# A change to a kernel

A Trainium2 kernel in raw Bass. Each change is traced through the code before it is run; then its result is given, and at the end why.

## The inputs

From the reference program:

~~~python
kernel_name = 'mk_gps_d2_gnn_r8_18c931'
~~~

The reference program's inputs, by name, type and shape:

~~~text
x: float32 [6250, 256]
src: int32 [100000]
dst: int32 [100000]
edge_weight: float32 [100000]
L0_gnn_W_l: float32 [256, 256]
L0_gnn_b_l: float32 [256]
L0_gnn_W_r: float32 [256, 256]
L0_gnn_b_r: float32 [256]
L0_gnn_att: float32 [8, 32]
L0_gnn_bias: float32 [256]
L0_mix_Wq: float32 [256, 256]
L0_mix_bq: float32 [256]
L0_mix_Wk: float32 [256, 256]
L0_mix_bk: float32 [256]
L0_mix_Wv: float32 [256, 256]
L0_mix_bv: float32 [256]
L0_mix_Wfc: float32 [256, 256]
L0_mix_bfc: float32 [256]
L0_ffn_Wg: float32 [256, 8]
L0_ffn_bg: float32 [8]
L0_ffn_W1: float32 [8, 256, 512]
L0_ffn_b1: float32 [8, 512]
L0_ffn_W2: float32 [8, 512, 256]
L0_ffn_b2: float32 [8, 256]
L1_gnn_W1: float32 [256, 64]
L1_gnn_b1: float32 [64]
L1_gnn_W2: float32 [64, 256]
L1_gnn_b2: float32 [256]
L1_mix_w_qkv: float32 [256, 768]
L1_mix_b_qkv: float32 [768]
L1_mix_kln_g: float32 [32]
L1_mix_kln_b: float32 [32]
L1_mix_vln_g: float32 [32]
L1_mix_vln_b: float32 [32]
L1_mix_w1: float32 [256, 256]
L1_mix_b1: float32 [256]
L1_mix_w2: float32 [256, 256]
L1_mix_b2: float32 [256]
L1_ffn_gate_w: float32 [256, 8]
L1_ffn_gate_b: float32 [8]
L1_ffn_w1: float32 [8, 256, 1024]
L1_ffn_b1: float32 [8, 1024]
L1_ffn_w2: float32 [8, 1024, 256]
L1_ffn_b2: float32 [8, 256]
~~~

## The kernel

This version passes the check below. Parts that the changes do not touch are left out, as marked.

~~~python
from contextlib import ExitStack
import numpy as np
import concourse.bass as bass
from concourse import mybir
ALU = mybir.AluOpType
ACT = mybir.ActivationFunctionType
AX = mybir.AxisListType
F32 = mybir.dt.float32
BF16 = mybir.dt.bfloat16
I32 = mybir.dt.int32
U32 = mybir.dt.uint32
U8 = mybir.dt.uint8
P = 128
N = 6250
D = 256
# ... lines 16 to 44 left out
NE = 8
# ... lines 46 to 49 left out
F1 = 1024
CAP = -(-5 * N // (4 * NE))
CT = (CAP + P - 1) // P
# ... lines 53 to 83 left out
    last = min(n for _, _, n in stages) // unroll
# ... lines 85 to 95 left out
def at_least(k, n):
    return not isinstance(k, int) or k >= n
# ... lines 98 to 106 left out
def edge_steps(nc, m, a):
    with ExitStack() as ctx:
        def sb(name, shape, dt=F32):
            return ctx.enter_context(nc.sbuf_tensor("es_" + name, shape, dt))
        def ps(name):
            return ctx.enter_context(nc.psum_tensor("es_" + name, [P, 512], F32))
# ... lines 113 to 162 left out
        with nc.Block(no_gpsimd_drain=True) as block:
            @block.sync
            def _(sp):
                tiles = a["dst"][0:(NT - 1) * P].rearrange("(t e) -> e t", e=P)
                sp.dma_start(ends[:, 0, 0:NT - 1], tiles[0:1, :], allow_slow_non_contiguous=True).then_inc(endsin, 16)
                sp.dma_start(ends[:, 1, 0:NT - 1], tiles[P - 1:P, :], allow_slow_non_contiguous=True).then_inc(endsin, 16)
# ... lines 169 to 181 left out
                sp.dma_start(m.btab_d.rearrange("(j p) -> p j", p=P), bint[:, :], allow_slow_non_contiguous=True).then_inc(stored, 16)
                sp.wait_ge(planned, 3)
                sp.dma_start(m.ptab_d.rearrange("(j p) -> p j", p=P), pint[:, :], allow_slow_non_contiguous=True).then_inc(stored, 16)
                sp.wait_ge(planned, 4)
                sp.dma_start(m.stab_d.rearrange("(j p) -> p j", p=P), sint[:, :], allow_slow_non_contiguous=True).then_inc(stored, 16)
                sp.wait_ge(planned, 5)
                sp.dma_start(m.need_d.rearrange("(j p) -> p j", p=P), nint[:, :], allow_slow_non_contiguous=True).then_inc(stored, 16)
# ... lines 189 to 387 left out
def projection_weights(nc, m, ctx):
    def sb(name, shape):
        return ctx.enter_context(nc.sbuf_tensor("pn_" + name, shape, F32))
    m.flb = ctx.enter_context(nc.sbuf_tensor("es_flb", [P, SJ, P], BF16))
    m.projections = (sb("wl", [P, KC, LW]), sb("wr", [P, KC, LW]), sb("wlt", [P, KC, D]), sb("wrt", [P, KC, D]),
                     sb("bl", [P, LW]), sb("br", [P, LW]), sb("bcol", [P, 2, KC]), sb("attc", [P, KC]))
def load_projections(act, m, a):
# ... lines 395 to 398 left out
    for out, w in ((bl[:, 0:D], "L0_gnn_b_l"), (br[:, 0:D], "L0_gnn_b_r")):
        act.dma_start(out, a[w].partition_broadcast(P)).then_inc(m.weighted, 16)
    for out, w in ((bcol[:, 0, :], "L0_gnn_b_l"), (bcol[:, 1, :], "L0_gnn_b_r")):
        act.dma_start(out, a[w].rearrange("(c p) -> p c", p=P), allow_slow_non_contiguous=True).then_inc(m.weighted, 16)
    act.dma_start(attc[:, :], a["L0_gnn_att"].rearrange("h c -> (h c)").rearrange("(c p) -> p c", p=P), allow_slow_non_contiguous=True).then_inc(m.weighted, 16)
def project_nodes(nc, m, a):
    with ExitStack() as ctx:
        def sb(name, shape, dt=F32):
            return ctx.enter_context(nc.sbuf_tensor("pn_" + name, shape, dt))
# ... lines 408 to 419 left out
        bank = [ctx.enter_context(nc.psum_tensor(f"pn_bank{i}", [P, 512], F32)) for i in range(8)]
# ... lines 421 to 427 left out
        with nc.Block() as block:
            @block.sync
            def _(sp):
# ... lines 431 to 435 left out
                sp.dma_start(m.need, ends_of_groups, allow_slow_non_contiguous=True).then_inc(m.stored, 16)
# ... lines 437 to 565 left out
def score_edges(nc, m, a):
    with ExitStack() as ctx:
        def sb(name, shape, dt=F32):
            return ctx.enter_context(nc.sbuf_tensor("se_" + name, shape, dt))
        def ps(name, shape, dt=F32):
            return ctx.enter_context(nc.psum_tensor("se_" + name, shape, dt))
# ... lines 572 to 589 left out
        with nc.Block() as block:
# ... lines 591 to 605 left out
            def _(sp):
                def load_locals(h, u, r):
# ... lines 608 to 612 left out
                    sp.dma_start(dlb[:, u // 2, :], m.dlr_d[bass.ds(g * GS, GS), :].rearrange("k e -> (k e)").partition_broadcast(P))\
# ... lines 614 to 689 left out
            def _(act):
                act.dma_start(attb[:, :], a["L0_gnn_att"].rearrange("h c -> (h c)").partition_broadcast(P)).then_inc(s["att_in"], 16)
# ... lines 692 to 702 left out
                for g in range(CH + late):
                    spread(g, g % 2, g // 2)
                    if g >= late:
                        c = g - late
                        act.dma_start(key[c * H:(c + 1) * H, :], kd[c].partition_broadcast(H)).then_inc(s["keys"], 16)
# ... lines 708 to 728 left out
def normalise_edges(nc, m, a):
    with ExitStack() as ctx:
        def sb(name, shape, dt=F32):
            return ctx.enter_context(nc.sbuf_tensor("ne_" + name, shape, dt))
        cols, carry, fix = sb("cols", [P, 4]), sb("carry", [P, 2]), sb("fix", [P, 4])
        rows = sb("rows", [1, 6, 2, P])
        bank = [ctx.enter_context(nc.psum_tensor(f"ne_bank{i}", [P, 512], F32)) for i in range(4)]
# ... lines 736 to 741 left out
        fold = [ctx.enter_context(nc.psum_tensor(f"ne_fold{i}", [P, 512], F32)) for i in range(4)]
# ... lines 743 to 749 left out
        with nc.Block() as block:
# ... lines 751 to 776 left out
            def _(sp):
# ... lines 778 to 781 left out
                sp.dma_start(bq[:, :], a["L0_mix_bq"].rearrange("(c p) -> p c", p=P), allow_slow_non_contiguous=True).then_inc(s["weights"], 16)
                sp.dma_start(m.fbias[:, :], a["L0_gnn_bias"].partition_broadcast(P)).then_inc(s["weights"], 16)
                sp.dma_start(bfc[:, :], a["L0_mix_bfc"].partition_broadcast(P)).then_inc(s["weights"], 16)
# ... lines 785 to 949 left out
def aggregate_edges(nc, m, a):
    with ExitStack() as ctx:
        def sb(name, shape, dt=F32):
            return ctx.enter_context(nc.sbuf_tensor("ae_" + name, shape, dt))
# ... lines 954 to 957 left out
        sums = ctx.enter_context(nc.psum_tensor("ae_sums", [P, BANKS, 512], F32))
# ... lines 959 to 1042 left out
def expert_weights0(nc, m, ctx):
    FC = F0 // P
    m.w1_0 = m.big0[:, 0:KC * NE * F0].rearrange("p (c n) -> p c n", c=KC)
    m.b1_0 = m.big0[:, KC * NE * F0:KC * NE * F0 + NE * FC]
    n = NS * H // (NE * D)
    rest = ctx.enter_context(nc.sbuf_tensor("w2_0", [P, FC - n, NE * D], F32))
    m.w2_0 = [m.ex[:, c * NE * D:(c + 1) * NE * D] for c in range(n)] + [rest[:, c, :] for c in range(FC - n)]
    m.b2_0 = ctx.enter_context(nc.sbuf_tensor("b2_0", [P, NE, D], F32))
# ... lines 1051 to 1055 left out
def attend_and_route0(nc, m, a):
    with ExitStack() as ctx:
        def sb(name, shape, dt=F32):
            return ctx.enter_context(nc.sbuf_tensor("ar_" + name, shape, dt))
# ... lines 1060 to 1078 left out
        bank = [ctx.enter_context(nc.psum_tensor(f"ar_bank{i}", [P, 512], F32)) for i in range(8)]
        s = {n: m.sem("ar_" + n) for n in ("weights masks sqrt chain mixed res_ready stat var std "
                                           "xn_ready xt_made xt_ready g_made g_back counted totals t_ready f_ready slots sent0 sent1 sent2 "
                                           "experts biases ended blanked").split()}
# ... lines 1083 to 1092 left out
        with nc.Block(no_gpsimd_drain=True) as block:
            @block.sync
            def _(sp):
                for k in range(NB):
# ... lines 1097 to 1101 left out
                    if k == 2:
                        sp.dma_start(wg[:, :, :], a["L0_ffn_Wg"].rearrange("(c p) n -> p c n", p=P)).then_inc(s["weights"], 16)
                        sp.dma_start(bg[:, :], a["L0_ffn_bg"].partition_broadcast(P)).then_inc(s["weights"], 16)
                sp.wait_ge(s["mixed"], NB)
                for e in range(NE):
                    sp.dma_start(m.b2_0[:, e, :], a["L0_ffn_b2"][e].partition_broadcast(P)).then_inc(s["biases"], 16)
# ... lines 1108 to 1116 left out
                sp.wait_ge(s["biases"], 16 * NE)
# ... lines 1118 to 1225 left out
                    V.tensor_tensor(both[:, :, :], mask1[:, :, :], mask2[:, :, :], ALU.add).then_inc(s["counted"], 1)
# ... lines 1227 to 1318 left out
            def _(act):
# ... lines 1320 to 1337 left out
                act.dma_start(m.b1_0, a["L0_ffn_b1"].rearrange("e (f p) -> p (e f)", p=P), allow_slow_non_contiguous=True)\
# ... lines 1339 to 1391 left out
def experts0(nc, m, a):
    with ExitStack() as ctx:
        def sb(name, shape, dt=F32):
            return ctx.enter_context(nc.sbuf_tensor("e0_" + name, shape, dt))
        FC = F0 // P
        w1, b1, w2, b2 = m.w1_0, m.b1_0, m.w2_0, m.b2_0
# ... lines 1398 to 1400 left out
        ht, y = sb("ht", [P, 2, FC, UN]), sb("y", [P, 2, 2, D])
        bank = [ctx.enter_context(nc.psum_tensor(f"e0_bank{i}", [P, 512], F32)) for i in range(8)]
# ... lines 1403 to 1408 left out
        with nc.Block(no_gpsimd_drain=True) as block:
# ... lines 1410 to 1421 left out
            def _(dve):
# ... lines 1423 to 1438 left out
                def bias2(j, u, r):
# ... lines 1440 to 1445 left out
                    V.tensor_tensor(y[:, u, :, :], y_ps[u][:, :].rearrange("p (t d) -> p t d", t=2),
                                    b2[:, bass.ds(e, 1), :].to_broadcast([P, 2, D]), ALU.add).then_inc(s["y_ready"], 1)
# ... lines 1448 to 1460 left out
            def _(act):
# ... lines 1462 to 1466 left out
                def gelu(j, u, r):
# ... lines 1468 to 1470 left out
                    for f in range(FC):
                        if f % 2 == 0:
                            act.wait_ge(s["h_made"], 2 * j + f // 2 + 1)
                        nc.scalar.activation(ht[:, u, f, :], hidden(u, f), ACT.Gelu, bias=b1[:, bass.ds(e * FC + f, 1)])\
# ... lines 1475 to 1477 left out
            def _(pe):
# ... lines 1479 to 1487 left out
                def up(j, u, r):
                    pe.wait_ge(s["w_ready"], j + 1)
                    pe.wait_ge(s["xt_ready"], j + 1)
                    if at_least(j, 2):
                        pe.wait_ge(s["ht_ready"], FC * (j - 1))
                    for f in range(FC):
# ... lines 1494 to 1499 left out
                def down(j, u, r):
# ... lines 1501 to 1503 left out
                    pe.wait_ge(s["ht_ready"], FC * (j + 1))
                    if at_least(j, 2):
                        pe.wait_ge(s["y_ready"], j - 1)
                    for t in range(2):
                        for c in range(FC):
                            last = nc.tensor.matmul(y_ps[u][:, t * D:(t + 1) * D], ht[:, u, c, t * P:(t + 1) * P], w2[c][:, bass.ds(e * D, D)],
                                                    start=(c == 0), stop=(c == FC - 1))
                    last.then_inc(s["y_made"], 1)
                pipeline(pe, T0, 2, (0, turn), (1, up), (2, down))
def combine_and_project(nc, m, a):
    with ExitStack() as ctx:
        def sb(name, shape, dt=F32):
            return ctx.enter_context(nc.sbuf_tensor("cp_" + name, shape, dt))
# ... lines 1517 to 1521 left out
        bank = [ctx.enter_context(nc.psum_tensor(f"cp_bank{i}", [P, 512], F32)) for i in range(6)]
# ... lines 1523 to 1630 left out
def convolve(nc, m, a, which):
    with ExitStack() as ctx:
        def sb(name, shape, dt=F32):
            return ctx.enter_context(nc.sbuf_tensor(f"v{which}_" + name, shape, dt))
        NR = NG // 2
        rows = m.big0[:, 2 * NB * MH:2 * NB * MH + RING * MH].rearrange("p (r n) -> p r n", n=MH)
        oh = sb("oh", [P, 2, GS, P])
        xt = sb("xt", [P, D])
        bank = [ctx.enter_context(nc.psum_tensor(f"v{which}_bank{i}", [P, 512], F32)) for i in range(8)]
        s = {n: m.sem(f"v{which}_" + n) for n in "in0 in1 tiles_in oh_ready summed added started xt_in weights".split()}
        landed = [s["in0"], s["in1"]]
        iota = bank[3 + which][:, 0:P]
        table = m.t_d.rearrange("b p n -> (b p) n")
        if which == 0:
            wkv, bkv = sb("wkv", [P, KC, 2, H, HC]), sb("bkv", [P, 2, H, HC])
            wmean, bmean = sb("wmean", [P, KC, 2, H]), sb("bmean", [P, 2, H])
            kvb, sq = sb("kvb", [P, 2, H, HC]), sb("sq", [P, 2, H, HC])
            var, std, rstd = sb("var", [P, 2, H]), sb("std", [P, 2, H]), sb("rstd", [P, 2, H])
            kn, vn = sb("kn", [P, KC, P + 1]), sb("vn", [P, D])
            b1row = sb("b1row", [P, MH])
            s.update({n: m.sem("v0_" + n) for n in ("chain centred kv_made kvb_ready squared summed16 var_ready std_ready rstd_ready "
                                                    "kn_ready kv_used scaled biased table stored sums_out").split()})
            mixed = s["kv_made"]
        else:
            w2, b2 = sb("w2", [P, KC, D]), sb("b2", [P, D])
            ht, xb = sb("ht", [P, KC, P]), sb("xb", [P, D])
            wqt, w1 = sb("wqt", [P, KC, D]), sb("w1", [P, KC, D])
            bq, b1 = sb("bq", [P, KC]), sb("b1", [P, KC])
            kg, kb = sb("kg", [P, HC]), sb("kb", [P, HC])
            vg, vb = sb("vg", [P, 1]), sb("vb", [P, 1])
            kvt, sk, kvw = sb("kvt", [P, KC, P]), sb("sk", [P, KC, P]), sb("kvw", [P, KC, D])
            t_ps, m2_ps = (bank[i][:, :].rearrange("p (c d) -> p c d", c=KC) for i in (5, 6))
            s.update({n: m.sem("v1_" + n) for n in ("ht_made ht_ready out_made xn_ready xb_ready mixed res_ready "
                                                    "fold_in chain kvt t_made t_back m2_made folded emptied later").split()})
            mixed = s["ht_made"]
        with nc.Block() as block:
            @block.gpsimd
            def _(pool):
                for g in range(TG):
                    if g >= 2:
                        pool.wait_ge(landed[g % 2], 16 * GS * (g // 2))
                        pool.sem_inc(s["tiles_in"], 1)
                    if g + NB // GS + 2 > RING // GS:
                        pool.wait_ge(s["summed"], g + NB // GS + 2 - RING // GS)
                    for t in range(g * GS, min((g + 1) * GS, NT)):
                        nc.gpsimd.indirect_dma_start(rows[:, t % RING, :], None, table,
                                                     bass.IndirectOffsetOnAxis(ap=m.srct[:, t:t + 1], axis=0)).then_inc(landed[g % 2], 16)
                for g in (TG - 2, TG - 1):
                    pool.wait_ge(landed[g % 2], 16 * (GS * (g // 2) + min(GS, NT - g * GS)))
                    pool.sem_inc(s["tiles_in"], 1)
            @block.sync
            def _(sp):
                if which == 0:
                    w = a["L1_mix_w_qkv"].rearrange("(c p) (h t d) -> c t p h d", p=P, h=H, t=3)
                    b = a["L1_mix_b_qkv"].rearrange("(h t d) -> t h d", h=H, t=3)
                    for t in range(2):
                        for c in range(KC):
                            sp.dma_start(wkv[:, c, t, :, :], w[c, 1 + t]).then_inc(s["weights"], 16)
                        sp.dma_start(bkv[:, t, :, :], b[1 + t].partition_broadcast(P)).then_inc(s["weights"], 16)
                    sp.dma_start(b1row[:, :], a["L1_gnn_b1"].partition_broadcast(P)).then_inc(s["weights"], 16)
                else:
                    for out, v in ((kg[:, :], a["L1_mix_kln_g"].partition_broadcast(P)), (kb[:, :], a["L1_mix_kln_b"].partition_broadcast(P)),
                                   (wqt[:, :, :], a["WqT1"].rearrange("(c p) n -> p c n", p=P)),
                                   (w1[:, :, :], a["L1_mix_w1"].rearrange("(c p) n -> p c n", p=P))):
                        sp.dma_start(out, v).then_inc(s["fold_in"], 16)
                    for h in range(P // HC):
                        o = slice(h * HC, (h + 1) * HC)
                        for out, v in ((vg, "L1_mix_vln_g"), (vb, "L1_mix_vln_b")):
                            sp.dma_start(out[o, :], a[v].rearrange("(p c) -> p c", c=1), allow_slow_non_contiguous=True).then_inc(s["fold_in"], 16)
                    sp.dma_start(b1[:, :], a["L1_mix_b1"].rearrange("(c p) -> p c", p=P), allow_slow_non_contiguous=True).then_inc(s["fold_in"], 16)
                    for h in range(H):
                        p0 = h * HC % P
                        sp.dma_start(bq[p0:p0 + HC, h * HC // P:h * HC // P + 1],
                                     a["L1_mix_b_qkv"][3 * h * HC:(3 * h + 1) * HC].rearrange("(p c) -> p c", c=1),
                                     allow_slow_non_contiguous=True).then_inc(s["fold_in"], 16)
                    sp.dma_start(w2[:, :, :], a["L1_mix_w2"].rearrange("(c p) n -> p c n", p=P)).then_inc(s["weights"], 16)
                    sp.dma_start(b2[:, :], a["L1_mix_b2"].partition_broadcast(P)).then_inc(s["weights"], 16)
                    sp.wait_ge(s["emptied"], 1)
                    sp.dma_start(m.last_w2[0:MH, :], a["L1_gnn_W2"]).then_inc(s["later"], 16)
# ... lines 1710 to 1722 stand in the diff
                        sp.dma_start(m.t_d[7 * c:7 * c + 7].rearrange("b p n -> p b n"), m.table[:, 7 * c:7 * c + 7, :]).then_inc(s["stored"], 16)
                    sp.wait_ge(s["stored"], 16 * (NB // 7))
            @block.vector
            def _(dve):
                V = nc.vector
                if which == 1:
                    V.memset(m.last_w2[:, :], 0.0).then_inc(s["emptied"], 1)
                V.tensor_copy(iota, m.iota[:, :]).then_inc(s["started"], 1)
                V.tensor_copy(m.agg[:, :, :], m.table[:, :, :]).then_inc(s["started"], 1)
                dve.wait_ge(s["started"], 2)
                if which == 0:
                    c = Chain(dve, s["chain"])
                    dve.wait_ge(s["weights"], 16 * (2 * (KC + 1) + 1))
                    for w, mean in [(wkv[:, q], wmean[:, q]) for q in range(KC)] + [(bkv, bmean)]:
                        for t in range(2):
                            c.did(V.tensor_reduce(mean[:, t, :], w[:, t, :, :], AX.X, ALU.add))
                            c.sync()
                            c.did(V.scalar_tensor_tensor(w[:, t, :, :], mean[:, t, :].unsqueeze(2).to_broadcast([P, H, HC]),
                                                         -1.0 / HC, w[:, t, :, :], ALU.mult, ALU.add))
                    c.sync()
                    V.memset(kn[:, :, P:P + 1], 1.0).then_inc(s["centred"], 1)
                def one_hot(g, u):
                    if at_least(g, 2):
                        dve.wait_ge(s["summed"], g - 1)
                    V.tensor_tensor(oh[:, u, :, :], iota.unsqueeze(1).to_broadcast([P, GS, P]),
                                    m.dl[:, bass.ds(g * GS, GS)].unsqueeze(2).to_broadcast([P, GS, P]),
                                    ALU.is_equal).then_inc(s["oh_ready"], 1)
                def add(g, u):
                    dve.wait_ge(s["summed"], g + 1)
                    blocks = blocks_of(nc, m, mybir.EngineType.DVE, g * GS, GS)
                    for k in range(GS):
                        t = g * GS + k
                        if at_least(t, 1):
                            dve.wait_ge(s["added"], t)
                        V.tensor_tensor(of_block(m.agg, blocks[k]), of_block(m.agg, blocks[k]), bank[u][:, k * MH:(k + 1) * MH],
                                        ALU.add).then_inc(s["added"], 1)
                def variance(k, u, r):
                    dve.wait_ge(s["squared"], k + 1)
                    V.tensor_reduce(var[:, :, :], sq[:, :, :, :], AX.X, ALU.add).then_inc(s["summed16"], 1)
                    dve.wait_ge(s["summed16"], k + 1)
                    if at_least(k, 1):
                        dve.wait_ge(s["std_ready"], k)
                    V.tensor_scalar(var[:, :, :], var[:, :, :], 1.0 / HC, EPS, ALU.mult, ALU.add).then_inc(s["var_ready"], 1)
                def scale(k, u, r):
                    dve.wait_ge(s["std_ready"], k + 1)
                    if at_least(k, 1):
                        dve.wait_ge(s["kv_used"], k)
                        dve.wait_ge(s["kn_ready"], 2 * k)
                    V.reciprocal(rstd[:, :, :], std[:, :, :]).then_inc(s["rstd_ready"], 1)
                    dve.wait_ge(s["rstd_ready"], k + 1)
                    wide = rstd[:, :, :].unsqueeze(3).to_broadcast([P, 2, H, HC])
                    V.tensor_tensor(kn[:, :, 0:P].rearrange("p c (h d) -> p c h d", d=HC),
                                    kvb[:, 0, :, :].rearrange("p (c h) d -> p c h d", c=KC),
                                    rstd[:, 0, :].rearrange("p (c h) -> p c h", c=KC).unsqueeze(3).to_broadcast([P, KC, H // KC, HC]),
                                    ALU.mult).then_inc(s["kn_ready"], 1)
                    V.tensor_tensor(vn[:, :].rearrange("p (h d) -> p h d", d=HC), kvb[:, 1, :, :], wide[:, 1],
                                    ALU.mult).then_inc(s["kn_ready"], 1)
                def add_bias(k, u, r):
                    dve.wait_ge(s["kv_made"], k + 1)
                    if at_least(k, 1):
                        dve.wait_ge(s["kn_ready"], 2 * k)
                    V.tensor_tensor(kvb[:, :, :, :].rearrange("p t h d -> p (t h d)"), bank[2][:, :],
                                    bkv[:, :, :, :].rearrange("p t h d -> p (t h d)"), ALU.add).then_inc(s["kvb_ready"], 1)
                def normalise(k, u, r):
                    if at_least(k, 1):
                        dve.wait_ge(s["res_ready"], k)
                    V.tensor_scalar(xb[:, :], of_block(m.acc, k)[:, 0:D], m.mean[:, bass.ds(k, 1)], m.rstd[:, bass.ds(k, 1)],
                                    ALU.subtract, ALU.mult).then_inc(s["xn_ready"], 1)
                    dve.wait_ge(s["xn_ready"], k + 1)
                    V.tensor_tensor(xb[:, :], xb[:, :], b2[:, :], ALU.add).then_inc(s["xb_ready"], 1)
                def finish(k, u, r):
                    dve.wait_ge(s["xb_ready"], k + 1)
                    dve.wait_ge(s["out_made"], k + 1)
                    V.tensor_tensor(xb[:, :], xb[:, :], bank[3][:, 0:D], ALU.add).then_inc(s["mixed"], 1)
                    dve.wait_ge(s["mixed"], k + 1)
                    res = of_block(m.acc, k)[:, 0:D]
                    V.tensor_tensor(res, res, xb[:, :], ALU.add).then_inc(s["res_ready"], 1)
# ... lines 1800 to 1815 left out
                def fold():
# ... lines 1817 to 1837 left out
                    V.tensor_tensor(m.c2[:, :], b1[:, :], bank[7][:, 0:KC], ALU.add).then_inc(s["folded"], 1)
# ... lines 1839 to 1945 left out
def finish_and_route1(nc, m, a):
    with ExitStack() as ctx:
        def sb(name, shape, dt=F32):
            return ctx.enter_context(nc.sbuf_tensor("fr_" + name, shape, dt))
# ... lines 1950 to 1963 left out
        bank = [ctx.enter_context(nc.psum_tensor(f"fr_bank{i}", [P, 512], F32)) for i in range(8)]
# ... lines 1965 to 1976 left out
        with nc.Block(no_gpsimd_drain=True) as block:
            @block.sync
            def _(sp):
                for g in range(NGR):
                    b0, b1 = G * g, min(G * g + G, NB - 1)
                    sp.wait_ge(s["res_ready"], G * (g + 1))
                    sp.dma_start(m.out[b0 * P:b1 * P, :].rearrange("(b p) d -> p b d", p=P), m.acc[:, b0:b1, 0:D]).then_inc(s["res_out"], 16)
# ... lines 1984 to 2152 left out
            def _(act):
                w1_, w2_ = weights1(m)
                loads = [(w1_[:, e, c, :], a["L1_ffn_w1"][e, c * P:(c + 1) * P, :]) for e in range(2) for c in range(KC)]
                loads += [(w2_[:, e, f, :], a["L1_ffn_w2"][e, f * P:(f + 1) * P, :]) for e in range(2) for f in range(F1 // P)]
# ... lines 2157 to 2192 left out
                            act.wait_ge(s["l_in"], g - 1)
                            nc.scalar.activation(gap[:, :, :], gap[:, :, :], ACT.Exp).then_inc(s["exped"], 1)
                    if g < NGR:
                        act.wait_ge(s["var"], g + 1)
                        nc.scalar.activation(m.tmp1[:, G * g:G * g + G], m.tmp0[:, G * g:G * g + G], ACT.Sqrt).then_inc(s["std"], 1)
                        normal(g)
                act.wait_ge(s["experts"], 16 * len(loads))
            @block.tensor
            def _(pe):
                def turn(k):
                    pe.wait_ge(s["u_ready"], k // G + 1)
                    if k >= 2:
                        pe.wait_ge(s["ut_ready"], k - 1)
                    nc.tensor.matmul(bank[k % 2][:, 0:P], us[:, k // G % 2, k % G, :], m.ident[:, :], start=True, stop=True).then_inc(s["ut_made"], 1)
                def project(k):
                    pe.wait_ge(s["ut_ready"], k + 1)
                    if k >= 2:
                        pe.wait_ge(s["res_ready"], k - 1)
                    nc.tensor.matmul(bank[2 + k % 2][:, 0:D], ut[:, k % 4, :], w2[:, :], start=True, stop=True).then_inc(s["made"], 1)
                def turn_normal(k):
                    if k >= 2:
                        pe.wait_ge(s["xt_ready"], k - 1)
                    if k % G == 0:
                        keep_warm(nc, bank[4 + k % 2][:, 0:D], m.ident[:, :], w2[:, :], 6)
                    pe.wait_ge(s["xn_ready"], k + 1)
                    for q in range(KC):
                        last = nc.tensor.transpose(bank[4 + k % 2][:, q * P:(q + 1) * P],
                                                   disp[k // G % DG][:, k % G, q * P:(q + 1) * P], m.ident[:, :])
                    last.then_inc(s["xt_made"], 1)
                def gate(k):
                    g, i = k // G, k % G
                    pe.wait_ge(s["xt_ready"], k + 1)
                    if i == 0 and g >= 1:
                        pe.wait_ge(s["g_back"], g)
                    for q in range(KC):
                        last = nc.tensor.matmul(gates(g)[:, i, :], xt[:, k % 4, q * P:(q + 1) * P], wg[:, q, :],
                                                start=(q == 0), stop=(q == KC - 1))
                    last.then_inc(s["g_made"], 1)
                pe.wait_ge(s["ones"], 2)
                for k in range(4):
                    turn(k)
                project(0)
                def rank(g):
                    pe.wait_ge(s["counted"], g + 1)
                    if g >= 2:
                        pe.wait_ge(s["slots"], g - 1)
                    flat = mask[:, :, :].rearrange("p b e -> p (b e)")
                    nc.tensor.matmul(ranks(g), tri[:, :], flat, start=True, stop=True)
                    nc.tensor.matmul(totals(g), m.ones[:, :], flat, start=True, stop=True).then_inc(s["totals"], 1)
                for g in range(NGR + 2):
                    for k in range(G * g, G * g + G):
                        if k + 4 < NB:
                            turn(k + 4)
                        if k + 1 < NB:
                            project(k + 1)
                        if 1 <= g <= NGR:
                            turn_normal(k - G)
                            if k > G * g:
                                gate(k - G - 1)
                        if g >= 2 and k % G == CHOSEN - 1:
                            rank(g - 2)
                    if 1 <= g <= NGR:
                        gate(G * g - 1)
def weights1(m):
    W, at = KC * F1, NB * MH
    return (m.big0[:, at:at + 2 * W].rearrange("p (u c f) -> p u c f", u=2, c=KC),
            m.big0[:, at + 2 * W:at + 4 * W].rearrange("p (u f d) -> p u f d", u=2, d=D))
def load_expert_weights1(eng, m, a, u, e, loaded):
    w1, w2 = weights1(m)
    eng.dma_start(w1[:, u, :, :], a["L1_ffn_w1"][bass.ds(e, 1)].rearrange("a (c p) f -> p (a c) f", p=P)).then_inc(loaded, 16)
    eng.dma_start(w2[:, u, :, :], a["L1_ffn_w2"][bass.ds(e, 1)].rearrange("a (f p) d -> p (a f) d", p=P)).then_inc(loaded, 16)
def experts1(nc, m, a):
    with ExitStack() as ctx:
        def sb(name, shape, dt=F32):
            return ctx.enter_context(nc.sbuf_tensor("e1_" + name, shape, dt))
        FC, UT = F1 // P, CT // 2
        UR = UT * P
# ... lines 2270 to 2276 stand in the diff
        ht, y = sb("ht", [P, FC, UR]), sb("y", [P, 2, UT, D])
        idx = sb("idx", [P, 2, UT], U32)
        consts, bad = sb("consts", [P, 3]), sb("bad", [P, 3, UT, D], mybir.dt.uint8)
        bank = [ctx.enter_context(nc.psum_tensor(f"e1_bank{i}", [P, 512], F32)) for i in range(8)]
        xt_ps, h_ps, y_ps = bank[0:2], bank[2:5], bank[5:8]
        s = {n: m.sem("e1_" + n) for n in ("biases w0 w1 x0 x1 x2 x3 y0 y1 xt_made xt_ready h_made h_ready down "
                                           "y_made y_ready indexed finished issued chain").split()}
        w_in, y_out = [s["w0"], s["w1"]], [s["y0"], s["y1"]]
        x_in = [s[f"x{u}"] for u in range(4)]
# ... lines 2286 to 2299 stand in the diff
                        load_expert_weights1(sp, m, a, u, e, w_in[u])
                pipeline(sp, NU, 4, (0, load))
            @block.gpsimd
            def _(pool):
                def scatter(j, v, r):
                    u = v % 2
                    pool.wait_ge(s["indexed"], j + 1)
                    pool.sem_inc(s["issued"], 1)
                    pool.wait_ge(s["finished"], j + 1)
                    pool.sem_inc(s["issued"], 1)
                    for t in range(UT):
                        nc.gpsimd.indirect_dma_start(m.out, bass.IndirectOffsetOnAxis(ap=idx[:, u, t:t + 1], axis=0),
                                                     y[:, u, t, :], None, bounds_check=N - 1, oob_is_err=False).then_inc(y_out[u], 16)
                pipeline(pool, NU, 4, (0, scatter))
                for u in range(2):
                    pool.wait_ge(y_out[u], 16 * UT * NU // 2)
            @block.vector
            def _(dve):
                V = nc.vector
                def turned(j, v, r):
                    dve.wait_ge(s["xt_made"], j + 1)
                    if at_least(j, 1):
                        dve.wait_ge(s["h_made"], FC * j)
                    if v % 2 == 0:
                        if at_least(j, 4):
                            dve.wait_ge(s["h_ready"], FC * (j - 2))
                        V.tensor_copy(b1e[:, v // 2, :], of_block(b1, 2 * r + v // 2))
                    for q in range(KC):
                        V.tensor_copy(xt[:, q, :], xt_ps[q][:, :]).then_inc(s["xt_ready"], 1)
                def finish(j, v, r):
# ... lines 2330 to 2335 stand in the diff
                    V.tensor_copy(idx[:, u, :], xs[v][:, :, RW - 1]).then_inc(s["indexed"], 1)
                    dve.wait_ge(s["y_ready"], UT * (j + 1))
                    c.at(j)
                    yu = y[:, u, :, :]
                    c.did(V.tensor_tensor(yu, yu, xs[v][:, :, 2 * D].unsqueeze(2).to_broadcast([P, UT, D]), ALU.mult))
                    c.sync()
                    c.did(V.tensor_tensor(bad[:, 0], yu, yu, ALU.not_equal))
                    c.did(V.tensor_scalar(bad[:, 1], yu, FMAX, None, ALU.is_gt))
                    c.did(V.tensor_scalar(bad[:, 2], yu, -FMAX, None, ALU.is_lt))
                    for i in range(3):
                        c.sync()
                        dve.sem_inc(s["issued"], 1)
                        c.did(V.copy_predicated(yu, bad[:, i], consts[:, i:i + 1].unsqueeze(2).to_broadcast([P, UT, D])))
                    c.sync()
                    V.tensor_tensor(yu, xs[v][:, :, D:2 * D], yu, ALU.add).then_inc(s["finished"], 1)
                c = Chain(dve, s["chain"])
                for i, v in enumerate((0.0, 10000.0, -10000.0)):
# ... lines 2353 to 2359 stand in the diff
                def relu(j, v, r):
                    if at_least(j, 1):
                        act.wait_ge(s["down"], j)
                    act.wait_ge(s["xt_ready"], KC * (j + 1))
                    for f in range(FC):
                        act.wait_ge(s["h_made"], FC * j + f + 1)
                        nc.scalar.activation(ht[:, f, 0:used[v % 2]], h_ps[f % 2][:, 0:used[v % 2]], ACT.Relu,
                                             bias=b1e[:, v // 2, f:f + 1]).then_inc(s["h_ready"], 1)
                pipeline(act, NU, 4, (0, relu))
            @block.tensor
            def _(pe):
                def turn(j, v, r):
                    pe.wait_ge(x_in[v], 16 * (r + 1))
                    if at_least(j, 1):
                        pe.wait_ge(s["xt_ready"], KC * j)
                    for q in range(KC):
                        for t in range(UT):
                            last = nc.tensor.transpose(xt_ps[q][:, t * P:(t + 1) * P], xs[v][:, t, q * P:(q + 1) * P], m.ident[:, :])
                    last.then_inc(s["xt_made"], 1)
                def up(j, v, r):
                    u, n = v // 2, used[v % 2]
                    if v % 2 == 0 and at_least(j, 4):
                        pe.wait_ge(w_in[u], 32 * r)
                    pe.wait_ge(s["xt_ready"], KC * (j + 1))
                    for f in range(FC):
                        if f >= 2 or at_least(j, 1):
                            pe.wait_ge(s["h_ready"], FC * j + f - 1)
                        for q in range(KC):
                            last = nc.tensor.matmul(h_ps[f % 2][:, 0:n], w1[:, u, q, f * P:(f + 1) * P], xt[:, q, 0:n],
                                                    start=(q == 0), stop=(q == KC - 1))
                        last.then_inc(s["h_made"], 1)
                def down(j, v, r):
                    u = v // 2
                    pe.wait_ge(s["h_ready"], FC * (j + 1))
                    for t in range(UT):
                        if t >= 2 or at_least(j, 1):
                            pe.wait_ge(s["y_ready"], UT * j + t - 1)
                        for f in range(FC):
                            last = nc.tensor.matmul(y_ps[(UT * v + t) % 2][:, 0:D], ht[:, f, t * P:(t + 1) * P], w2[:, u, f, :],
                                                    start=(f == 0), stop=(f == FC - 1))
                        last.then_inc(s["y_made"], 1)
                    nc.tensor.transpose(xt_ps[0][0:1, 0:P], m.ident[:, 0:1], m.ident[:, :]).then_inc(s["down"], 1)
                pipeline(pe, NU, 4, (1, up), (0, turn), (1, down))
def memory(nc, ctx):
    m = Chip()
    def sb(name, shape, dt=F32):
        return ctx.enter_context(nc.sbuf_tensor(name, shape, dt))
    def dram(name, shape, dt=F32):
        return nc.dram_tensor(name, shape, dt).ap()
    m.live = []
    def sem(name):
        m.live.append(nc.alloc_semaphore(name=name))
        return m.live[-1]
    m.sem = sem
    m.src_p, m.dst_p, m.w_p = dram("src_p", [EP], I32), dram("dst_p", [EP], I32), dram("w_p", [EP])
    m.btab_d, m.key_d = dram("btab_d", [SPAD], I32), dram("key_d", [SPAD, P])
    m.dlr_d = dram("dlr_d", [SPAD, P], BF16)
    m.xnt_d, m.xl_d = dram("xnt_d", [NB, P, D]), dram("xl_d", [NB, P, LW])
    m.ident, m.iota, m.ones = sb("ident", [P, P]), sb("iota", [P, P]), sb("ones", [P, P])
    tabs = sb("tabs", [4, NS], I32)
    m.btab, m.stab, m.need, m.ptab = tabs[0:1, :], tabs[1:2, :], tabs[2:3, 0:NG], tabs[3:4, :]
    m.last = sb("last", [1, NB], I32)
    m.need_d = dram("need_d", [SPAD], I32)
    m.bint, m.sint, m.nint = sb("bint", [P, SJ], I32), sb("sint", [P, SJ], I32), sb("nint", [P, SJ], I32)
    m.pint = sb("pint", [P, SJ], I32)
    m.src, m.dl = sb("src_steps", [P, NS], U32), sb("dl_steps", [P, NS])
    m.w = sb("w_steps", [P, NS])
    m.srct = sb("src_tiles", [P, NT], U32)
    m.stab_d, m.ptab_d = dram("stab_d", [SPAD], I32), dram("ptab_d", [SPAD], I32)
    m.buf0_d, m.y0_d = dram("buf0_d", [NE * REG + UN, TW]), dram("y0_d", [2 * NP, D])
    m.buf1_d = dram("buf1_d", [NE * CT * P, RW])
    m.dinv, m.prob, m.st, m.e8 = sb("dinv", [P, NB]), sb("prob", [P, NB]), sb("st", [P, NB, 6]), sb("e8", [P, NE])
    m.slots, m.erow, m.etab = sb("slots", [P, 2, NB], U32), sb("erow", [P, T0]), sb("etab", [1, T0], I32)
    m.rrow, m.rtab = sb("rrow", [1, T0]), sb("rtab", [1, T0], I32)
    m.xj_d = dram("xj_d", [2 * NG, P, GS // 2 * LW])
    m.ex = sb("ex", [P, NS * H])
    m.mean, m.rstd = sb("mean", [P, NB]), sb("rstd", [P, NB])
    m.tmp0, m.tmp1 = sb("tmp0", [P, NB]), sb("tmp1", [P, NB])
    m.kvt, m.bd = sb("kvt", [P, KC, P]), sb("bd", [P, KC, P])
    gram = sb("gram", [P, KC * (D + 1)])
    m.gram = gram[:, :].rearrange("p (c n) -> p c n", c=KC)
    m.t_d = dram("t_d", [NB, P, MH])
    m.m2, m.c2 = sb("m2", [P, KC, D]), sb("c2", [P, KC])
    m.big0, m.big1 = sb("big0", [P, 2 * CL]), sb("big1", [P, 2 * CL + 8])
    m.agg = m.big0[:, 0:NB * MH].rearrange("p (b n) -> p b n", n=MH)
    m.table = m.big0[:, NB * MH:2 * NB * MH].rearrange("p (b n) -> p b n", n=MH)
    return m
def build(nc, a, out):
    with ExitStack() as ctx:
        m = memory(nc, ctx)
        m.out = out
        with ExitStack() as proj:
            projection_weights(nc, m, proj)
            edge_steps(nc, m, a)
            project_nodes(nc, m, a)
            end_stage(nc, m)
        with ExitStack() as ffn:
            m.m0 = ffn.enter_context(nc.sbuf_tensor("mixing", [P, KC, D], F32))
            m.fbias = ffn.enter_context(nc.sbuf_tensor("mixing_bias", [P, D], F32))
            with ExitStack() as marks:
                m.run = marks.enter_context(nc.sbuf_tensor("run", [P, CL + 8], BF16))
                m.ends = marks.enter_context(nc.sbuf_tensor("ends_of_rows", [P, 2], F32))
                spare = P + CL + 2 * GS * LW
                m.first = m.big1[:, spare:spare + CL // 4].bitcast(U8)
                m.final = m.big1[:, 0:CL // 4].bitcast(U8)
                score_edges(nc, m, a)
                end_stage(nc, m)
                normalise_edges(nc, m, a)
                end_stage(nc, m)
            aggregate_edges(nc, m, a)
            end_stage(nc, m)
            expert_weights0(nc, m, ffn)
            attend_and_route0(nc, m, a)
            experts0(nc, m, a)
        combine_and_project(nc, m, a)
        end_stage(nc, m)
        convolve(nc, m, a, 0)
        end_stage(nc, m)
        with ExitStack() as last:
# ... lines 2479 to 2484 stand in the diff
        experts1(nc, m, a)
TURNED = {"L0_gnn_W_l": "W_lT", "L0_gnn_W_r": "W_rT", "L0_mix_Wk": "WkT", "L0_mix_Wv": "WvT", "L0_mix_Wfc": "WfcT"}
def laid_out(inputs):
    arrays = {n: np.ascontiguousarray(v) for n, v in inputs.items() if n not in ("L0_mix_Wk", "L0_mix_Wv", "L0_mix_Wfc")}
    for name, turned in TURNED.items():
        arrays[turned] = np.ascontiguousarray(np.asarray(inputs[name]).T)
    qkv = np.asarray(inputs["L1_mix_w_qkv"]).reshape(D, H, 3 * HC)
    arrays["WqT1"] = np.ascontiguousarray(qkv[:, :, 0:HC].reshape(D, D).T)
    return arrays
def kernel(**inputs):
    import concourse.bacc as bacc
    from concourse.bass_utils import run_bass_kernel_spmd
    nc = bacc.Bacc("TRN2", target_bir_lowering=False, num_devices=1)
    arrays = laid_out(inputs)
    a = {n: nc.dram_tensor("in_" + n, v.shape, mybir.dt.from_np(v.dtype), kind="ExternalInput").ap() for n, v in arrays.items()}
    out = nc.dram_tensor("out", (N, D), F32, kind="ExternalOutput").ap()
    build(nc, a, out)
    r = run_bass_kernel_spmd(nc, [{"in_" + n: v for n, v in arrays.items()}], core_ids=[0])
    return r.results[0]["out"]
~~~

## The check

Each version is built for the chip and then run in the instruction-level simulator with its race detector on. The run must end, and the outputs must be finite and agree with the reference within bounds. A version can fail by a data race, a semaphore race, a deadlock, NaN or inf, wrong values, a read of memory that it has not written, or a refusal by the build. The simulator fills memory that was never written with NaN and refuses most reads of bytes that still belong to an earlier tile.

## Change 1, to the kernel above

~~~diff
--- before.py
+++ after.py
@@ -1710,13 +1710,15 @@
                     sp.dma_start(m.last_w2[MH:MH + 1, :], a["L1_gnn_b2"].rearrange("(a n) -> a n", a=1)).then_inc(s["later"], 16)
                     sp.dma_start(m.last_wg[:, :, :], a["L1_ffn_gate_w"].rearrange("(c p) n -> p c n", p=P)).then_inc(s["later"], 16)
                     sp.dma_start(m.last_bg[:, :], a["L1_ffn_gate_b"].partition_broadcast(P)).then_inc(s["later"], 16)
+                    sp.dma_start(m.last_b1[:, :, :], a["L1_ffn_b1"].rearrange("e (f p) -> p e f", p=P), allow_slow_non_contiguous=True)\
+                        .then_inc(s["later"], 16)
                 def load(k, u, r):
                     if at_least(k, 1):
                         sp.wait_ge(mixed, k)
                     sp.dma_start(xt[:, :], block_rows(m.xnt_d, k)).then_inc(s["xt_in"], 16)
                 pipeline(sp, NB, 1, (0, load))
                 if which == 1:
-                    sp.wait_ge(s["later"], 64)
+                    sp.wait_ge(s["later"], 80)
                 if which == 0:
                     for c in range(NB // 7):
                         sp.wait_ge(s["table"], c + 1)
@@ -2270,7 +2272,7 @@
         used = (UR, CAP - UR)
         NU = 2 * NE
         w1, w2 = weights1(m)
-        b1, b2 = sb("b1", [P, NE, FC]), sb("b2", [P, NE, D])
+        b1, b2 = m.last_b1, sb("b2", [P, NE, D])
         b1e = sb("b1e", [P, 2, FC])
         room = [m.ex[:, i * UT * RW:(i + 1) * UT * RW] for i in range(3)] + [m.big0[:, 0:UT * RW]]
         xs, xt = [one.rearrange("p (t d) -> p t d", d=RW) for one in room], sb("xt", [P, KC, UR])
@@ -2286,14 +2288,13 @@
         with nc.Block(no_gpsimd_drain=True) as block:
             @block.sync
             def _(sp):
-                sp.dma_start(b1[:, :, :], a["L1_ffn_b1"].rearrange("e (f p) -> p e f", p=P), allow_slow_non_contiguous=True)\
-                    .then_inc(s["biases"], 16)
-                sp.dma_start(b2[:, :, :].rearrange("p e f -> p (e f)"), a["L1_ffn_b2"].rearrange("e f -> (e f)").partition_broadcast(P))\
-                    .then_inc(s["biases"], 16)
                 def load(j, v, r):
                     if at_least(j, 4):
                         sp.wait_ge(s["finished"], j - 3)
                     sp.dma_start(xs[v], m.buf1_d[bass.ds(j * UR, UR), :].rearrange("(t p) d -> p t d", p=P)).then_inc(x_in[v], 16)
+                    if not at_least(j, 2) and j == 1:
+                        sp.dma_start(b2[:, :, :].rearrange("p e f -> p (e f)"),
+                                     a["L1_ffn_b2"].rearrange("e f -> (e f)").partition_broadcast(P)).then_inc(s["biases"], 16)
                     if v % 2 == 0 and at_least(j, 4):
                         u, e = v // 2, 2 * r + v // 2
                         sp.wait_ge(s["down"], j - 2)
@@ -2330,6 +2331,8 @@
                     e, u = 2 * r + v // 2, v % 2
                     if at_least(j, 2):
                         dve.wait_ge(y_out[u], 16 * UT * (2 * r + v // 2))
+                    if not at_least(j, 1):
+                        dve.wait_ge(s["biases"], 16)
                     for t in range(UT):
                         dve.wait_ge(s["y_made"], UT * j + t + 1)
                         V.tensor_tensor(y[:, u, t, :], y_ps[(UT * v + t) % 2][:, 0:D], of_block(b2, e), ALU.add).then_inc(s["y_ready"], 1)
@@ -2353,7 +2356,6 @@
                     c.did(V.memset(consts[:, i:i + 1], v))
                 c.sync()
                 c.begin(7)
-                dve.wait_ge(s["biases"], 32)
                 pipeline(dve, NU, 4, (0, turned), (1, finish))
             @block.scalar
             def _(act):
@@ -2479,6 +2481,7 @@
             m.last_w2 = last.enter_context(nc.sbuf_tensor("last_w2", [P, D], F32))
             m.last_wg = last.enter_context(nc.sbuf_tensor("last_wg", [P, KC, NE], F32))
             m.last_bg = last.enter_context(nc.sbuf_tensor("last_bg", [P, NE], F32))
+            m.last_b1 = last.enter_context(nc.sbuf_tensor("last_b1", [P, NE, F1 // P], F32))
             convolve(nc, m, a, 1)
             end_stage(nc, m)
             finish_and_route1(nc, m, a)
~~~

### Trace

1. The hunks in order.
 - convolve, sync queue: a fifth DMA on `later`, writing `m.last_b1` from `L1_ffn_b1`.
 - convolve, sync queue: the final wait on `later` goes from 64 to 80.
 - experts1: `b1` becomes `m.last_b1`. The local `sb("b1", ...)` is gone and `b2` stays local.
 - experts1, sync queue: both bias DMAs at the head go. The `b2` DMA moves into `load`, at j == 1, after the x load, with `biases` +16.
 - experts1, DVE `finish`: a new wait for `biases` 16 at j == 0.
 - experts1, DVE prologue: `dve.wait_ge(s["biases"], 32)` goes.
 - build: `m.last_b1`, `[P, NE, F1 // P]` F32, is allocated as the fourth tensor of the `last` stack.

2. Does the count on `later` fit? The DMAs on `later` under `which == 1` are `last_w2[0:MH]`, `last_w2[MH:MH + 1]`, `last_wg`, `last_bg` and now `last_b1`. That is 5 × 16 = 80, and the wait is `sp.wait_ge(s["later"], 80)`. For these five DMAs, in flight together on one semaphore, only the full total counts, and 80 is the full total. Closed by that line.

3. Is the new DMA legal in shape? With F1 = 1024 and P = 128, `e (f p) -> p e f` gives [128, 8, 8]. The destination is [P, NE, F1 // P] = [128, 8, 8]. The pattern and the flag are those of the removed load. The destination's partitions come from dim 0. It writes bytes that the `last` stack owns while convolve runs. Closed.

4. Sizes in experts1: CAP = ceil(31250 / 32) = 977, CT = 8, UT = 4, UR = 512, FC = 8, NU = 16. `of_block(b1, 2 * r + v // 2)` takes one expert's row, 8 floats, into `b1e[:, v // 2, :]`. The new tensor has the same [P, NE, FC] form as the old one, so indexing does not change.

5. Does the moved `b2` load run exactly once? `at_least(k, n)` returns True for a symbolic k. The condition `not at_least(j, 2) and j == 1` is therefore true only for the integer j = 1. For j = 0 the second part is false, for j = 2 the first. The body of `pipeline` is left out, but the many `at_least(j, ...)` guards rely on early trips that carry integer j. One DMA gives `biases` = 16.

6. Can `finish(0)` wait for ever on that? The sync queue at j = 0 and j = 1 issues x loads 0 and 1, with no wait, since `if at_least(j, 4)` is false. The `b2` DMA follows directly. The DVE wait is for 16. No instruction before it on the sync queue depends on the DVE. There is no deadlock here. Later trips of `finish` read `b2` on the same queue after that wait. There are no other readers of `b2`. The addition is DVE's, so the `b2` data reach their reader safely.

7. The removed wait for 32 also covered `b1`. Who now orders the first read of `b1`, the DVE copy in `turned(0)`? The sync queue of convolve 1 waits for `later` 80 inside its Block, and `end_stage` and finish_and_route1 come before experts1. So the bytes were filled before experts1 started. The arrival of `b1` closes. Whether the bytes are kept is a separate question.

8. How long does `m.last_b1` own its bytes? In build, `with ExitStack() as last:` holds `last_w2`, `last_wg`, `last_bg`, `last_b1`, convolve 1, `end_stage` and finish_and_route1. The line `experts1(nc, m, a)` stands one indent further out, beside `with ExitStack() as last:`. The stack is closed before experts1 opens its own, so the four tensors are released. The name `m.last_b1` survives in Python, but the space is free for reuse.

9. What takes that space? Counting from the base of the `last` stack, in bytes per partition: `last_w2` 256 × 4 = 1024, at 0 to 1024. `last_wg`: KC = D / P = 2, so 2 × 8 × 4 = 64, at 1024 to 1088. `last_bg`: 32, at 1088 to 1120. `last_b1`: 64 × 4 = 256, at 1120 to 1376. In experts1 the first `sb` call is now `sb("b2", [P, NE, D])`, 8 × 256 × 4 = 8192 bytes. The lines before it only set `FC, UT`, `UR`, `used`, `NU` and the `weights1` views. With space handed out again from where `last` began, as scoped allocations are, `b2` covers 0 to 8192. That contains all of 1120 to 1376. Padding of the small tensors would move those numbers slightly and still leave them inside 8 KiB.

10. Which values collide? Bytes 1120 to 1376 are floats 280 to 344 of `b2`, which is expert 1, columns 24 to 87. The `b2` DMA broadcasts `L1_ffn_b2` over all 128 partitions and so overwrites every expert's `b1` row.

11. Is the first read ordered against that write? DVE, `turned(0)`: it waits for `xt_made` 1, then runs `V.tensor_copy(b1e[:, v // 2, :], of_block(b1, 2 * r + v // 2))`, reading bytes 1120 to 1152. `xt_made` comes from `turn(0)` on PE, which waits for `x_in[0]` 16, the x load of j = 0. The `b2` DMA is issued after x loads 0 and 1 and waits for nothing from DVE. The read waits for nothing from `biases`, because that wait now sits in `finish(0)`, one pipeline step later. The Trainium skill's DMA page says that DMAs are not ordered with one another, even on the same queue, and that the completion semaphore is the ordering there is. Neither access is ordered before the other: a write against a read of the same SBUF bytes.

12. What follows on later trips? `pipeline(dve, NU, 4, (0, turned), (1, finish))` puts `finish(0)` before the copy of `turned(2)`, either in step 1 or at the latest in the step after. From then on `b2` has landed. `turned(2)` copies e = 1, and by j = 14 e = 7, all out of `L1_ffn_b2` data. The relu bias of experts 1 to 7 would be finite and wrong. That comes on later trips, while the unordered pair occurs at j = 0.

13. Is it a read of unwritten memory? The bytes were written by convolve 1 and again by the `b2` DMA, so NaN fill is not what is met. Whether the builder objects to a handle whose scope has closed is not shown, and the verdict does not rest on it.

14. Space: `last` grows by 256 bytes and experts1 shrinks by 256. No sum is made here.

15. Weighing: counts, shapes and the moved wait all hold. The fault is the lifetime of `m.last_b1`, released before experts1 and covered by `b2`. The race detector should meet the DMA write of `b2` against the DVE read of `b1` in `turned(0)` first. Wrong biases for experts 1 to 7 rank second. The forecast is a data race.

Verdict before the run: it fails with a data race (chance of passing: 4 in 100).

### Result

The version failed with a data race.

~~~text
RaceCondition: Single-core race (core 0)
READ(last_b1) without proper synchronization with prior op WRITE(e1_b2) that updates e1_biases to 16, but this READ only waited on e1_biases >= 0 since its last clear or decrement (116 increments before that are not counted). The prior op is SDMA packets on HWDGE queue of SP (qSPDynamicHW) engines 0,1,2,3,4,5,6,7,8,9,10,11,12,13,14,15 (#1006 on engine 0).
Prior Instruction I-27503 :  SP DMACopy out=[dt.float32@e1_b2_set:[[2048, 128], [1, 2048]]] in=[dt.float32@in_L1_ffn_b2_set:[[0, 128], [1, 2048]]] queue=qSPDynamicHW mode=Copy oob_is_err=True cce_op=AluOpType.bypass single_packet=False ant_dge_precooked=True  update:S[e1_biases]+=16
Current Instruction I-27733 : DVE TensorCopy wait:S[e1_xt_made]>=1 out=[dt.float32@e1_b1e_set:[[16, 128], [1, 8]]] in=[dt.float32@last_b1_set:[[64, 128], [1, 8]]] 
~~~

## Trying a fix

Steps 8 to 11 found it: WRITE(e1_b2), 2048 floats per partition, is SP's I-27503; READ(last_b1), 8 floats after `e1_xt_made` 1 and no `e1_biases`, is DVE's I-27733. `m.last_b1` needs a scope outlasting experts1; `ctx`, entered before `last`, supplies it.

~~~diff
--- before.py
+++ after.py
@@ -2478,9 +2478,9 @@
         convolve(nc, m, a, 0)
         end_stage(nc, m)
+        m.last_b1 = ctx.enter_context(nc.sbuf_tensor("last_b1", [P, NE, F1 // P], F32))
         with ExitStack() as last:
             m.last_w2 = last.enter_context(nc.sbuf_tensor("last_w2", [P, D], F32))
             m.last_wg = last.enter_context(nc.sbuf_tensor("last_wg", [P, KC, NE], F32))
             m.last_bg = last.enter_context(nc.sbuf_tensor("last_bg", [P, NE], F32))
-            m.last_b1 = last.enter_context(nc.sbuf_tensor("last_b1", [P, NE, F1 // P], F32))
             convolve(nc, m, a, 1)
             end_stage(nc, m)
~~~

With `m.last_b1` owned by `ctx`, `b2` starts above its 256 bytes, so neither the race nor the wrong biases remain. convolve and finish_and_route1 need no more space than in the version that built; experts1 returns to its old total. `finish(0)` still waits for `biases` 16 before reading `b2`, and `later` 80 covers the fill. The remaining risk is a second fault after `turned(0)`, which the stopped run could not show. Chance of passing: 93 in 100.

The patched version passed the check.

The run confirms that moving `m.last_b1` to `ctx` removes the race without adding a wait; the patched version was not run on a chip. The patch cures the fault and keeps both moved loads. It gives up only the release of 256 bytes before experts1, which the local `b1` held there anyway. That `b2` starts directly above them is only likely, since the allocator is not printed; the cure needs only separate bytes.

## Why change 1 failed

The deciding scope is in the code, and the message bears out the reuse: a scoped tensor's bytes may be reused once its stack closes, even though the Python name is still usable. Before the change, `b1` and `b2` were both live local tensors of experts1, and `dve.wait_ge(s["biases"], 32)` preceded the pipeline. Restoring an early wait alone would order the accesses but leave `b1` overwritten. With the assumed layout and the order of the left-out `pipeline`, a chip would give wrong results: later rows of `b1` are copied after `finish(0)` has waited for `b2` to land over them (wrong values not run).

The trace in hindsight. The forecast before the run of the change was right. Step 8 decided it, and step 11 named the exact pair of accesses. The sizes recount to 256 bytes for `last_b1`, 8192 for `b2`, and floats 280 to 343 as expert 1, columns 24 to 87, given the assumed layout. Step 9 rested on a guess that space is handed out again from the base of `last`; the result confirms the overlap, not the offsets. Steps 5 and 12 rested on the left-out body of `pipeline`; the printed wait state bears out that `turned(0)` precedes the wait on `biases`. The doubt in step 13 about a closed handle is settled: the build accepted it. Wrong biases for experts 1 to 7 were not seen in a run of their own; the patched version passes the comparison of outputs.

To carry over. When a load is moved into an earlier stage, check that the tensor's allocation scope encloses its last reader, and which later tensor may take its bytes once the scope closes. When a combined wait moves later, check every read it used to precede.
